# A change to a kernel

A Trainium2 kernel in raw Bass. Each change is traced through the code before it is run; then its result is given, and at the end why.

## The inputs

From the reference program:

~~~python
kernel_name = 'mk_decoder_preln_d2_seqx_r4_246d3b'
~~~

The reference program's inputs, by name, type and shape:

~~~text
x: float32 [4, 1024, 256]
ctx_1024: float32 [4, 77, 256]
fside_BxS2_0: float32 [4, 77]
mask_BxS2_bk0: bool [4, 77]
mask_BxS2_ff1: float32 [4, 77]
L0_attn_Wq: float32 [256, 256]
L0_attn_bq: float32 [256]
L0_attn_Wk: float32 [256, 256]
L0_attn_bk: float32 [256]
L0_attn_Wv: float32 [256, 256]
L0_attn_bv: float32 [256]
L0_attn_Wo: float32 [256, 256]
L0_attn_bo: float32 [256]
L0_attn_rel_W: float32 [3, 512]
L0_attn_rel_b: float32 [3]
L0_attn_logical_bias: float32 [16, 3]
L0_attn_gate_W: float32 [16, 256]
L0_attn_gate_b: float32 [16]
L0_xattn_Wq_w: float32 [256, 256]
L0_xattn_Wq_b: float32 [256]
L0_xattn_Wkv_w: float32 [512, 256]
L0_xattn_Wkv_b: float32 [512]
L0_xattn_out_w: float32 [256, 256]
L0_xattn_out_b: float32 [256]
L0_ffn_w_gate: float32 [1024, 256]
L0_ffn_w_up: float32 [1024, 256]
L0_ffn_w_down: float32 [256, 1024]
L1_attn_Wq: float32 [256, 1024]
L1_attn_Wk: float32 [256, 1024]
L1_attn_Wv: float32 [256, 1024]
L1_attn_Wb: float32 [256, 8]
L1_attn_Wa: float32 [256, 8]
L1_attn_A_log: float32 [8]
L1_attn_dt_bias: float32 [8]
L1_attn_Wg: float32 [256, 1024]
L1_attn_o_norm_w: float32 [128]
L1_attn_Wo: float32 [1024, 256]
L1_attn_W_fc: float32 [256, 1024]
L1_attn_W_proj: float32 [1024, 256]
L1_xattn_wq: float32 [256, 256]
L1_xattn_wk: float32 [256, 256]
L1_xattn_wv: float32 [256, 256]
L1_xattn_ln_gamma: float32 [256]
L1_xattn_ln_beta: float32 [256]
L1_xattn_dense_w: float32 [256, 256]
L1_xattn_dense_b: float32 [256]
L1_ffn_Wq: float32 [256, 256]
L1_ffn_Wk_c: float32 [256, 64]
L1_ffn_Wv_c: float32 [256, 64]
L1_ffn_Wk: float32 [64, 256]
L1_ffn_Wv: float32 [64, 256]
L1_ffn_Wo: float32 [256, 256]
L1_ffn_W_shared_in: float32 [256, 1024]
L1_ffn_W_shared_out: float32 [512, 256]
L1_ffn_W1_shared: float32 [256, 1024]
L1_ffn_W2_experts: float32 [8, 512, 256]
L1_ffn_Wg_gate: float32 [256, 2]
L1_ffn_We_gate: float32 [256, 8]
L1_ffn_group_bias: float32 [2]
L1_ffn_expert_bias: float32 [8]
L1_ffn_norm1_w: float32 [256]
L1_ffn_norm2_w: float32 [256]
~~~

## The kernel

This version passes the check below. Parts that the changes do not touch are left out, as marked.

~~~python
import numpy as np
from contextlib import ExitStack
import concourse.bass as bass
from concourse import mybir
F32 = mybir.dt.float32
BF16 = mybir.dt.bfloat16
ALU = mybir.AluOpType
ACT = mybir.ActivationFunctionType
AX = mybir.AxisListType
P = 128
B, S, D = 4, 1024, 256
T = B * S
TILES = T // P
TPB = S // P
KD = D // P
NH = 16
HD = D // NH
# ... lines 18 to 20 left out
class Link:
    def __init__(self, eng, sem, per, turn=None):
        self.eng, self.sem, self.per, self.turn, self.n = eng, sem, per, turn, 0
    def __call__(self, ins):
        self.n += 1
        ins.then_inc(self.sem, 1)
        self.eng.wait_ge(self.sem, self.n if self.turn is None else self.turn * self.per + self.n)
    def alone(self, ins, passed):
        self.n += 1
        ins.then_inc(self.sem, 1)
        hold(self.eng, passed, self.sem, self.n if self.turn is None else self.turn * self.per + self.n)
    def done(self):
        assert self.turn is None or self.n == self.per, (self.n, self.per)
def hold(eng, passed, sem, value):
    eng.wait_ge(sem, value)
    eng.sem_inc(passed, 1)
class Room:
    def __init__(self, nc, ctx, stage):
        self.nc, self.ctx, self.stage, self.sems = nc, ctx, stage, []
        ctx.callback(self.leave)
        self.passed = self.sem("passed")
    def sb(self, name, shape, dt=F32):
        return self.ctx.enter_context(self.nc.sbuf_tensor(f"{self.stage}_{name}", shape, dt))
    def ps(self, name, shape, dt=F32):
        return self.ctx.enter_context(self.nc.psum_tensor(f"{self.stage}_{name}", shape, dt))
    def sem(self, name):
        self.sems.append(self.nc.alloc_semaphore(f"{self.stage}_{name}"))
        return self.sems[-1]
    def leave(self):
        self.nc.all_engine_barrier()
        self.nc.clear_and_free_semaphores(self.sems)
        self.nc.all_engine_barrier()
def rows_in(w):
    return w.rearrange("(c p) n -> p c n", p=P)
# ... lines 55 to 254 stand in the diff
    ROWS = SPLIT * HD
    NT = 2
    STREAM = NT * NH
    BODIES = TILES // NT
    PER = TPB // NT
    BUF = 4
    LAG = 2
    PUT = LAG + GR
    with ExitStack() as ctx:
        r = Room(nc, ctx, "attn0")
        ident = r.sb("ident", [P, P])
        kt = r.sb("kt", [ROWS, NH, S], BF16)
        qt = r.sb("qt", [ROWS, 2, NH, P], BF16)
        vs = r.sb("vs", [P, NB, D])
        v32 = r.sb("v32", [P, NB, NH, 32])
        lj = r.sb("lj", [P, 3, S])
        aux = r.sb("aux", [P, 4, 4 + 3 * NH])
# ... lines 272 to 279 left out
        row = r.sb("row", [P, 2, D])
        sc = [r.ps(f"s{n}", [P, 2, 512]) for n in range(2)]
        tp = [r.ps(f"tp{n}", [P, 4, P]) for n in range(2)]
        op = [r.ps(f"op{n}", [P, GR, P]) for n in range(2)]
        names = ("id_in consts k_in0 k_in1 k_in2 k_in3 v_in v_ready lj_in q_in0 q_in1 aux_in0 aux_in1 aux_in2 aux_in3 q_free "
                 "ex_done sum_done ln_done rel_done "
                 "u_done mix_done ns_done qk_done exp_done tp_done pt_done pv_done os_done ot_done row_done out0 out1 chain")
        m = {n: r.sem(n) for n in names.split()}
        block = ctx.enter_context(nc.Block())
        def bodies(eng):
            yield 0, 0, 0
            with eng.Fori(0, B - 1) as b:
# ... lines 292 to 298 left out
        final = lambda v, z: isinstance(v, int) and tile(v, z) == TILES - 1
        def need(eng, name, value):
            if not isinstance(value, int) or value > 0:
                eng.wait_ge(m[name], value)
# ... lines 303 to 305 left out
        def _(sp):
            def queries(j, z):
                for slot in range(SPLIT):
                    sp.dma_start(qt[slot * HD:(slot + 1) * HD, z],
                                 d["q3"][Q_PART[slot], :, bass.ds(j * P, P)].rearrange("(h e) t -> e h t", e=HD)
                                 ).then_inc(m[f"q_in{z}"], 16)
            def gates(j, s):
                sp.dma_start(aux[:, s], d["aux"][bass.ds(j * P, P), :]).then_inc(m[f"aux_in{s}"], 16)
            def keys(b, g):
                for slot in range(SPLIT):
                    sp.dma_start(kt[slot * HD:(slot + 1) * HD, g * GR:(g + 1) * GR],
                                 d["k3"][K_PART[slot], g * GR * HD:(g + 1) * GR * HD, bass.ds(b * S, S)]
                                 .rearrange("(h e) t -> e h t", e=HD)).then_inc(m[f"k_in{g}"], 16)
            def values(b):
                sp.dma_start(vs[:], d["v0"][bass.ds(b * S, S), :].rearrange("(n p) c -> p n c", p=P)).then_inc(m["v_in"], 16)
            def relations(b):
                sp.dma_start(lj[:], d["ljd"][:, bass.ds(b * S, S)].partition_broadcast(P)).then_inc(m["lj_in"], 16)
            def next_tile(j, y):
                hold(sp, r.passed, m["q_free"], j - 1)
                queries(j, y % 2)
                if not isinstance(j, int) or j + 1 < TILES:
                    gates(j + 1, (y + 1) % 4)
            gates(0, 0)
            relations(0)
            sp.dma_start(ident[:], d["ident"]).then_inc(m["id_in"], 16)
# ... lines 331 to 334 left out
            gates(1, 1)
            queries(1, 1)
            gates(2, 2)
            with sp.Fori(0, B - 1) as b:
# ... lines 339 to 346 left out
                for g in range(GR):
                    hold(sp, r.passed, m["qk_done"], b * TPB * NH + (TPB - 1) * NH + (g + 1) * GR)
# ... lines 349 to 353 left out
        def _(pool):
            pool.memset(v32[:, :, :, HD + 1:], 0.0)
            pool.memset(v32[:, :, :, HD:HD + 1], 1.0).then_inc(m["consts"], 1)
            pool.wait_ge(m["consts"], 1)
# ... lines 358 to 365 left out
            for v, k, b in bodies(pool):
                for x in range(STREAM):
# ... lines 368 to 374 left out
                    pool.tensor_scalar(u[:, x % 4], rel[:, z % 2, 1], aux[:, s, 4 + NH + h:5 + NH + h],
                                       aux[:, s, 4 + 2 * NH + h:5 + 2 * NH + h], ALU.mult, ALU.add).then_inc(m["u_done"], 1)
# ... lines 377 to 379 left out
        def _(dve):
            dve.sem_inc(m["ns_done"], 4)
            dve.sem_inc(m["row_done"], 1)
# ... lines 383 to 385 left out
            def mix(v, k, x):
# ... lines 387 to 390 left out
                dve.scalar_tensor_tensor(u[:, x % 4], rel[:, z % 2, 0], aux[:, slot_of(k, z), 4 + h:5 + h], u[:, x % 4], ALU.mult, ALU.add
                                         ).then_inc(m["mix_done"], 1)
            def score(v, x):
                dve.wait_ge(m["mix_done"], head(v, x) + 1)
                dve.wait_ge(m["qk_done"], head(v, x) + 1)
# ... lines 396 to 406 left out
            def normalise(v, z):
                link = Link(dve, m["chain"], 1, tile(v, z))
# ... lines 409 to 412 left out
                dve.tensor_tensor(row[:, z % 2].rearrange("p (h e) -> p h e", e=HD), o[:, :, 0:HD],
                                  rs[:].rearrange("p (h o) -> p h o", o=1).to_broadcast([P, NH, HD]), ALU.mult).then_inc(m["row_done"], 1)
# ... lines 415 to 425 left out
        def _(act):
            act.preload_act_table_set("natural_log_exp_and_others")
            def relation(v, k, z, b, n):
# ... lines 429 to 434 left out
                c, sign, bias = ((0, 1.0, 0), (1, 1.0, 1), (0, -1.0, 3), (2, 1.0, 2))[n]
# ... lines 436 to 438 left out
            def relation_log(v, z):
                act.wait_ge(m["sum_done"], tile(v, z) * 2 + 2)
                act.activation(rel[:, z % 2], rel[:, z % 2], ACT.Ln, bias=1.0).then_inc(m["ln_done"], 1)
            def relation_end(v, z):
                act.wait_ge(m["ln_done"], tile(v, z) + 1)
                act.activation(rel[:, z % 2], rel[:, z % 2], ACT.Exp, scale=-1.0).then_inc(m["rel_done"], 1)
            def copies(v, y):
                if y % GR == 0:
                    act.wait_ge(m["pv_done"], v * (STREAM // GR) + y // GR + 1)
                for k in range(2):
                    act.wait_ge(m["tp_done"], head(v, y) * 2 + k + 1 + 2 * BUF)
                    act.activation(pt[:, y % (2 * GR), 4 * k:4 * k + 4], tp[k][:], ACT.Copy).then_inc(m["pt_done"], 1)
            def evacuate(v, z):
                act.wait_ge(m["pv_done"], tile(v, z) * GR + GR + 2)
                need(act, "ot_done", tile(v, z))
                act.activation(os_[:], op[z % 2][:], ACT.Copy).then_inc(m["os_done"], 1)
            def store(v, z):
                act.wait_ge(m["row_done"], tile(v, z) + 2)
# ... lines 457 to 484 left out
        def _(pe):
            pe.wait_ge(m["id_in"], 16)
            pe.sem_inc(m["pv_done"], 2)
            pe.sem_inc(m["tp_done"], 2 * BUF)
# ... lines 489 to 511 left out
                        need(pe, "row_done", tile(v, g // GR))
# ... lines 513 to 521 left out
            def turn(v, z):
                pe.wait_ge(m["os_done"], tile(v, z) + 1)
                for g in range(GR):
                    ins = pe.transpose(op[z % 2][:, g], os_[:, g], ident[:])
                ins.then_inc(m["ot_done"], 1)
# ... lines 527 to 540 left out
def stage_mid0(nc, d):
    SK = 77
    GR = 4
    with ExitStack() as ctx:
        r = Room(nc, ctx, "mid0")
        ident = r.sb("ident", [P, P])
        wo, wq, wk, wv = [r.sb(n, [P, KD, D]) for n in ("wo", "wq", "wk", "wv")]
        wx = r.sb("wx", [P, GR, D])
        bo, bx = r.sb("bo", [P, D]), r.sb("bx", [P, D])
        bq, bk, bks = r.sb("bq", [P, KD]), r.sb("bk", [P, KD]), r.sb("bks", [P, KD])
# ... lines 551 to 561 left out
        st, mv = r.sb("st", [P, 2, 6]), r.sb("mv", [P, 2, 2])
        var, rstd, half, eps = [r.sb(n, [P, 2]) for n in ("var", "rstd", "half", "eps")]
        xn, xt, qt = r.sb("xn", [P, 2, D]), r.sb("xt", [P, 2, D]), r.sb("qt", [P, 2, D])
# ... lines 565 to 569 left out
        ps = [r.ps(f"ps{z}", [P, 2, D]) for z in range(2)]
# ... lines 571 to 577 left out
        LOADS = 17
        def pairs(eng, before, after=None):
# ... lines 580 to 590 left out
        def _(sp):
# ... lines 592 to 603 left out
            def load(p):
                for z in range(2):
                    hold(sp, r.passed, e["free"][z], p + 1)
                    sp.dma_start(a[:, z], d["attn"][bass.ds((p * 2 + z) * P, P), :]).then_inc(e["in"][z], 16)
                    sp.dma_start(x[:, z], d["x"][bass.ds((p * 2 + z) * P, P), :]).then_inc(e["in"][z], 16)
# ... lines 609 to 623 left out
        def _(pool):
# ... lines 625 to 629 left out
            def root(p):
                for z in range(2):
                    pool.wait_ge(e["mv"][z], p + 1)
                    pool.tensor_tensor(var[:, z:z + 1], mv[:, z, 1:2], eps[:, z:z + 1], ALU.add).then_inc(m["pchain"], 1)
                    pool.wait_ge(m["pchain"], p * 2 + z + 1)
                    pool.tensor_tensor(rstd[:, z:z + 1], var[:, z:z + 1], half[:, z:z + 1], ALU.pow).then_inc(e["rstd"][z], 1)
# ... lines 636 to 640 left out
        def _(dve):
            dve.wait_ge(m["w_in"], 16 * 15)
            dve.tensor_scalar(bks[:], bk[:], HD ** -0.5, None, ALU.mult).then_inc(m["consts"], 1)
# ... lines 644 to 672 left out
            def norm(p):
                for z in range(2):
                    dve.wait_ge(e["rstd"][z], p + 1)
                    dve.tensor_scalar(xn[:, z], x1[:, z], mv[:, z, 0:1], rstd[:, z:z + 1], ALU.subtract, ALU.mult).then_inc(e["xn"][z], 1)
# ... lines 677 to 709 left out
        def _(act):
            act.wait_ge(m["w_in"], 16 * 15)
            act.wait_ge(m["consts"], 2)
            def context(b):
# ... lines 714 to 716 left out
                for c in range(KD):
                    act.activation(kt[:, c], ps[0][:, 0, c * SK:(c + 1) * SK], ACT.Identity, bias=bks[:, c:c + 1],
                                   scale=HD ** -0.5).then_inc(m["kv_done"], 1)
# ... lines 720 to 755 left out
        def _(pe):
# ... lines 757 to 806 left out
            def turn(p, z):
                pe.wait_ge(e["pr"][z], p + 1)
                if z:
                    pe.wait_ge(e["pt_c"][0], p + 1)
                for h in range(NH):
                    ins = pe.transpose(sc[0:SK, h // GR, (h % GR) * P:(h % GR + 1) * P], pr[:, z, h], ident[:])
                ins.then_inc(e["pt_mm"][z], 1)
# ... lines 814 to 851 left out
def stage_ffn0(nc, d):
    INNER = 1024
    KI = INNER // P
    ROUND = 12582912.0
    with ExitStack() as ctx:
        r = Room(nc, ctx, "ffn0")
        identb = r.sb("identb", [P, P], BF16)
        ident = r.sb("ident", [P, P])
# ... lines 860 to 864 left out
        st, mv = r.sb("st", [P, 2, 6]), r.sb("mv", [P, 2, 2])
        var, rstd, half, eps = [r.sb(n, [P, 2]) for n in ("var", "rstd", "half", "eps")]
        xn = r.sb("xn", [P, 2, D])
# ... lines 868 to 875 left out
        tp = [r.ps(f"tp{z}", [P, KI, P], BF16) for z in range(2)]
# ... lines 877 to 881 left out
        PAIRS = TILES // 2
# ... lines 883 to 887 left out
        def _(sp):
# ... lines 889 to 892 left out
            def load(p):
                for z in range(2):
                    hold(sp, r.passed, e["free"][z], p + 1)
                    hold(sp, r.passed, e["kept"][z], p)
                    sp.dma_start(x[:, z], d["x2"][bass.ds((p * 2 + z) * P, P), :]).then_inc(e["in"][z], 16)
# ... lines 898 to 915 left out
                    pool.tensor_tensor(var[:, z:z + 1], mv[:, z, 1:2], eps[:, z:z + 1], ALU.add).then_inc(m["pchain"], 1)
                    pool.wait_ge(m["pchain"], p * 2 + z + 1)
                    pool.tensor_tensor(rstd[:, z:z + 1], var[:, z:z + 1], half[:, z:z + 1], ALU.pow).then_inc(e["rstd"][z], 1)
# ... lines 919 to 1050 left out
DK = 128
GD = GH * DK
def stage_gdn_in(nc, d):
    NC = 3 * GD // 512
    with ExitStack() as ctx:
        r = Room(nc, ctx, "gin")
        ident = r.sb("ident", [P, P])
# ... lines 1058 to 1060 left out
        st, mv = r.sb("st", [P, 2, 6]), r.sb("mv", [P, 2, 2])
        va, rstd = r.sb("va", [P, 2, 2]), r.sb("rstd", [P, 2, 2])
        half = r.sb("half", [P, 2 * GH])
        ssq, junk = r.sb("ssq", [P, 2]), r.sb("junk", [P, 2, D])
        xn, xt = r.sb("xn", [P, 2, D]), r.sb("xt", [P, 2, KD, P])
# ... lines 1066 to 1069 left out
        tp = [r.ps(f"tp{z}", [P, KD, P]) for z in range(2)]
# ... lines 1071 to 1076 left out
        PAIRS = TILES // 2
# ... lines 1078 to 1083 left out
        def _(sp):
# ... lines 1085 to 1088 left out
            def load(p):
                for z in range(2):
                    hold(sp, r.passed, e["free"][z], p + 1)
                    sp.dma_start(x[:, z], d["x3"][bass.ds((p * 2 + z) * P, P), :]).then_inc(e["in"][z], 16)
# ... lines 1093 to 1111 left out
                    pool.tensor_tensor(rstd[:, z, 0:1], va[:, z, 0:1], half[:, 0:1], ALU.pow).then_inc(e["rstd"][z], 1)
# ... lines 1113 to 1144 left out
                    dve.tensor_scalar(xn[:, z], xn[:, z], rstd[:, z, 1:2], None, ALU.mult).then_inc(e["xn"][z], 1)
# ... lines 1146 to 1218 left out
def stage_gdn_core(nc, d):
# ... lines 1220 to 1225 left out
    with ExitStack() as ctx:
        r = Room(nc, ctx, "core")
        ident = r.sb("ident", [P, P])
# ... lines 1229 to 1235 left out
        qk = r.sb("qk", [P, 2, 2, GH, DK])
# ... lines 1237 to 1247 left out
        st, sd = r.sb("S", [P, GH, DK]), r.sb("Sd", [P, GH, DK])
# ... lines 1249 to 1261 left out
        def need(eng, name, value):
            if not isinstance(value, int) or value > 0:
                eng.wait_ge(m[name], value)
# ... lines 1265 to 1570 left out
        def _(pe):
# ... lines 1572 to 1580 left out
            for c, q, a, x in steps(pe):
                def turn(k):
                    y = x + 2
                    if k == 0:
                        pause(pe, f"qk_in{y % 2}", (a - y) * 8 + 16 * (y // 2) + 16)
                    if k < 2:
                        need(pe, "at_done", (a - 1) * 4 + k + 3)
                    else:
                        need(pe, "kq_c", a * 4 + k - 1)
                    for h in range(2):
                        pe.transpose(pa[k % 2][:, 2 * h], qk[:, y % 2, 1, 2 * k + h], ident[:])
                        ins = pe.transpose(pa[k % 2][:, 2 * h + 1], qk[:, y % 2, 0, 2 * k + h], ident[:])
                    ins.then_inc(m["tr_done"], 1)
# ... lines 1594 to 1603 left out
                def product(l):
# ... lines 1605 to 1743 left out
def stage_gdn_out(nc, d):
    FF = 1024
    KF = FF // P
    PAIRS = TILES // 2
    with ExitStack() as ctx:
        r = Room(nc, ctx, "gout")
        ident = r.sb("ident", [P, P])
# ... lines 1751 to 1754 left out
        st, mv = r.sb("st", [P, 2, 6]), r.sb("mv", [P, 2, 2])
        va, rstd = r.sb("va", [P, 2, 3]), r.sb("rstd", [P, 2, 3])
        half = r.sb("half", [P, GH])
        ssq, junk = r.sb("ssq", [P, 2, 2]), r.sb("junk", [P, 2, 2, D])
        xk, xin, xn, xt, xm, mn, mt, base, y = [r.sb(n, [P, 2, D]) for n in "xk xin xn xt xm mn mt base y".split()]
        sq = r.sb("sq", [P, 2, GD])
        no, ro = r.sb("no", [P, 2, GH]), r.sb("ro", [P, 2, GH])
        gate, ff = r.sb("gate", [P, 2, GD]), r.sb("ff", [P, 2, FF])
        ot, ft = r.sb("ot", [P, 2, GD]), r.sb("ft", [P, 2, FF])
        ps = [r.ps(f"ps{z}", [P, 2, 512]) for z in range(2)]
# ... lines 1765 to 1776 left out
        def _(sp):
# ... lines 1778 to 1781 left out
            def load(p):
                for z in range(2):
                    hold(sp, r.passed, e["x_free"][z], 2 * p + 2)
                    sp.dma_start(x[:, z], d["x3"][bass.ds((p * 2 + z) * P, P), :]).then_inc(e["x_in"][z], 16)
                for z in range(2):
                    hold(sp, r.passed, e["o_free"][z], p + 1)
                    sp.dma_start(o[:, z], d["o"][bass.ds((p * 2 + z) * P, P), :]).then_inc(e["o_in"][z], 16)
# ... lines 1789 to 1798 left out
        def _(pool):
            pool.memset(half[:], -0.5).then_inc(m["consts"], 1)
            pool.wait_ge(m["consts"], 1)
            def root(p, signal, done, k):
                for z in range(2):
                    pool.wait_ge(e[signal][z], p + 1)
                    pool.tensor_tensor(rstd[:, z, k:k + 1], va[:, z, k:k + 1], half[:, 0:1], ALU.pow).then_inc(e[done][z], 1)
# ... lines 1806 to 1811 left out
                    pool.sem_inc(e["x_free"][z], 1)
# ... lines 1813 to 1824 left out
                dve.sem_inc(e["x_free"][z], 2)
# ... lines 1826 to 1836 left out
                    dve.sem_inc(e["x_free"][z], 1)
# ... lines 1838 to 1842 left out
                    dve.tensor_scalar(xn[:, z], xin[:, z], rstd[:, z, 1:2], None, ALU.mult).then_inc(e["xn"][z], 1)
# ... lines 1844 to 1903 left out
            def gates(p):
                step(p, "xt_mm", "xt_c", lambda z: act.activation(xt[:, z], ta[z][:, 0], ACT.Copy))
                step(p, "g_mm", "g_c", lambda z: act.activation(wide(gate[:, z]), ps[z][:], ACT.Silu))
# ... lines 1907 to 1936 left out
            def product(dst, left, w, n):
                chunks = w.shape[1]
                for k in range(chunks):
                    ins = pe.matmul(dst, left[:, k * P:(k + 1) * P], w[:, k, n[0]:n[1]],
                                    start=k == 0, stop=k == chunks - 1)
                return ins
# ... lines 1943 to 1992 left out
def stage_lin(nc, d):
    SK = 77
    NZ = 4
    GROUPS = TILES // NZ
# ... lines 1997 to 2000 left out
        ident = r.sb("ident", [P, P])
        wq, wk, wv = [r.sb(n, [P, KD, D]) for n in ("wq", "wk", "wv")]
        lg, lb = r.sb("lg", [P, D]), r.sb("lb", [P, D])
# ... lines 2004 to 2009 left out
        half = r.sb("half", [P, 2])
        x = r.sb("x", [P, NZ, D])
        st, mv = r.sb("st", [P, NZ, 2, 6]), r.sb("mv", [P, NZ, 2, 2])
        va, rs = r.sb("va", [P, NZ, 2]), r.sb("rs", [P, NZ, 2])
        xn, xt, q, qt = [r.sb(n, [P, NZ, D]) for n in ("xn", "xt", "q", "qt")]
        den = r.sb("den", [P, NZ, NH])
        att = r.sb("att", [P, NZ, D])
        tp, mm = [[r.ps(f"{a}{z}", [P, 512]) for z in range(NZ)] for a in ("tp", "mm")]
# ... lines 2018 to 2021 left out
        split = lambda v: v.rearrange("p (c n) -> p c n", n=P)
# ... lines 2023 to 2066 left out
                dve.sem_inc(e["x_free"][z], 1)
# ... lines 2068 to 2104 left out
                def stats(v, z, k, eps, signal):
                    link.alone(dve.bn_stats(st[:, z, k], v), r.passed)
                    link(dve.bn_aggr(mv[:, z, k], st[:, z, k]))
                    dve.tensor_scalar(va[:, z, k:k + 1], mv[:, z, k, 1:2], eps, None, ALU.add).then_inc(e[signal][z], 1)
# ... lines 2109 to 2113 left out
                    dve.tensor_scalar(xn[:, z], x[:, z], mv[:, z, 0, 0:1], rs[:, z, 0:1], ALU.subtract, ALU.mult).then_inc(e["xn"][z], 1)
                    dve.wait_ge(e["xn"][z], p + 1)
                    dve.sem_inc(e["x_free"][z], 1)
# ... lines 2117 to 2166 left out
            def turn(p, signal, src, done):
                for z in range(NZ):
                    pe.wait_ge(e[signal][z], p + 1)
                    for c in range(KD):
                        ins = pe.transpose(tp[z][:, c * P:(c + 1) * P], src[:, z, c * P:(c + 1) * P], ident[:])
                    ins.then_inc(e[done][z], 1)
            def product(p, signal, left, w, n, done):
                for z in range(NZ):
                    pe.wait_ge(e[signal][z], p + 1)
                    for k in range(KD):
                        ins = pe.matmul(mm[z][:, 0:n], left[:, z, k * P:(k + 1) * P], w[:, k], start=k == 0, stop=k == KD - 1)
                    ins.then_inc(e[done][z], 1)
# ... lines 2179 to 2183 left out
def stage_lin_out(nc, d):
    NZ = 4
    GROUPS = TILES // NZ
    with ExitStack() as ctx:
        r = Room(nc, ctx, "linout")
        ident = r.sb("ident", [P, P])
        wd = r.sb("wd", [P, KD, D])
        lg, lb, bd = r.sb("lg", [P, D]), r.sb("lb", [P, D]), r.sb("bd", [P, D])
        half = r.sb("half", [P, 2])
        a, at, x, y, src = [r.sb(n, [P, NZ, D]) for n in ("a", "at", "x", "y", "src")]
        st, mv = r.sb("st", [P, NZ, 2, 6]), r.sb("mv", [P, NZ, 2, 2])
        va, rs = r.sb("va", [P, NZ, 2]), r.sb("rs", [P, NZ, 2])
        tp, mm = [[r.ps(f"{n}{z}", [P, KD, P]) for z in range(NZ)] for n in ("tp", "mm")]
# ... lines 2197 to 2234 left out
                dve.sem_inc(e["x_free"][z], 1)
            with dve.Fori(0, GROUPS) as p:
                link = Link(dve, m["chain"], NZ * (3 + 4 + 2), p)
                def stats(v, z, k, eps, signal):
                    link.alone(dve.bn_stats(st[:, z, k], v), r.passed)
                    link(dve.bn_aggr(mv[:, z, k], st[:, z, k]))
                    dve.tensor_scalar(va[:, z, k:k + 1], mv[:, z, k, 1:2], eps, None, ALU.add).then_inc(e[signal][z], 1)
# ... lines 2242 to 2253 left out
                    dve.sem_inc(e["x_free"][z], 1)
# ... lines 2255 to 2284 left out
def stage_pre1(nc, d):
    G = 4
    W = G * P
    DC = D // 4
    HALVES = S // W
    GROUPS = B * HALVES
    with ExitStack() as ctx:
        r = Room(nc, ctx, "pre1")
        ident = r.sb("ident", [P, P])
        wq = [r.sb(f"wq{n}", [P, KD, D]) for n in range(2)]
        wc = r.sb("wc", [P, KD, 2 * DC])
        wk = [r.sb(f"wk{n}", [DC, D]) for n in range(2)]
# ... lines 2297 to 2299 left out
        xt = r.sb("xt", [P, KD, W])
        kvc = r.sb("kvc", [2 * DC, W])
        t1, t2, qf, qr = [r.sb(n, [P, 2, W]) for n in ("t1", "t2", "qf", "qr")]
        parts = r.sb("parts", [P, 2, 3, W], BF16)
        row = r.sb("row", [P, G, D])
        tp = [r.ps(f"tp{n}", [P, KD, P]) for n in range(2)]
        qk = [[r.ps(f"qk{n}_{a}", [P, W]) for a in range(2)] for n in range(2)]
        kvp = r.ps("kvp", [2 * DC, W])
        rowp = r.ps("rowp", [P, D])
# ... lines 2309 to 2344 left out
            dve.sem_inc(m["x_free"], 1)
            dve.sem_inc(m["qk_free"], 2)
# ... lines 2347 to 2356 left out
                    dve.sem_inc(m["qk_free"], 1)
# ... lines 2358 to 2362 left out
                    dve.sem_inc(m["parts_done"], 1)
# ... lines 2364 to 2380 left out
            pe.sem_inc(m["xt_done"], 2)
# ... lines 2382 to 2389 left out
                pe.sem_inc(m["x_free"], 1)
# ... lines 2391 to 2409 left out
def stage_attn1(nc, d):
    NB = S // P
    GR = 4
    W = 512
    QT = W // P
    GC = GR * HD
# ... lines 2416 to 2423 left out
        ident = r.sb("ident", [P, P])
# ... lines 2425 to 2435 left out
        row = r.sb("row", [P, 2, QT, GC])
        mp = [r.ps(f"mp{n}", [P, W]) for n in range(2)]
        st = [r.ps(f"st{n}", [P, 2, W]) for n in range(2)]
# ... lines 2439 to 2527 left out
            def split(v, w):
                it = v * BODY + w
                link = Link(dve, m["schain"], 4, it)
                hold(dve, r.passed, m["nm_mm"], it + 1)
                link(dve.tensor_copy(nf[:], tb[0:GR * QT, 0]))
                dve.wait_ge(m["nt_out"], it * 16)
                link(dve.tensor_copy(nt[:, 0], nf[:]))
                link(dve.tensor_tensor(nr[:], nf[:], nt[:, 0], ALU.subtract))
                link(dve.tensor_copy(nt[:, 1], nr[:]))
                dve.tensor_tensor(nt[:, 2], nr[:], nt[:, 1], ALU.subtract).then_inc(m["nt_done"], 1)
                link.done()
# ... lines 2539 to 2661 left out
def stage_moe(nc, d):
    HID = 512
# ... lines 2664 to 2668 left out
    PAIRS = TILES // 2
# ... lines 2670 to 2673 left out
        ident = r.sb("ident", [P, P])
# ... lines 2675 to 2680 left out
        before = r.sb("before", [P, NE, NE])
        half = r.sb("half", [P, 1])
        a, src, x5, at, xs, x, xt, acc, y = [r.sb(n, [P, 2, D]) for n in "a src x5 at xs x xt acc y".split()]
# ... lines 2684 to 2689 left out
        ps = [[r.ps(f"ps{z}{a_}", [P, HID]) for a_ in range(2)] for z in range(2)]
        tp = [r.ps(f"tp{z}", [P, HID]) for z in range(2)]
# ... lines 2692 to 2729 left out
            def root(p, k, signal, done, z):
                pool.wait_ge(e[signal][z], p + 1)
                pool.tensor_tensor(rs[:, z, k:k + 1], va[:, z, k:k + 1], half[:], ALU.pow).then_inc(e[done][z], 1)
# ... lines 2733 to 2768 left out
            e["chain"] = [r.sem(f"last_chain{z}") for z in range(2)]
# ... lines 2770 to 3028 left out
~~~

## The check

Each version is built for the chip and then run in the instruction-level simulator with its race detector on. The run must end, and the outputs must be finite and agree with the reference within bounds. A version can fail by a data race, a semaphore race, a deadlock, NaN or inf, wrong values, a read of memory that it has not written, or a refusal by the build. The simulator fills memory that was never written with NaN and refuses most reads of bytes that still belong to an earlier tile. The race detector takes semaphore waits and drains, with what follows from them, as order. Queue order serves between TensorE's matmuls and transposes, except in the row-tile case below; on another engine it does not order a compute instruction's write after an earlier compute instruction's read, whatever the distance. It also counts as data races, when nothing orders them, two engines on one PSUM bank and 32-partition quadrant, reads included; two matmuls from different row tiles of one tiling mode into one bank and quadrant; and two Pool instructions in which different Q7 cores both read or both write the same 16 partitions, the cores being counted from each operand's start partition. A wait on an engine's compute instruction covers its earlier compute instructions. Most reads of SBUF or PSUM bytes last written under another tensor's name are refused, padding included.

## Change 1, to the kernel above

~~~diff
--- before.py
+++ after.py
@@ -55,200 +55,279 @@
 def stage_pre0(nc, d):
     G = 4
     W = G * P
-    NR = D + NH + 3
+    GROUPS = T // W
+    N = 4 * GROUPS
+    NR = D + NH + 4
+    NA = 4 + 3 * NH
+    PAIRS = ((1, 0), (2, 0), (2, 1), (0, 1))
     with ExitStack() as ctx:
         r = Room(nc, ctx, "pre0")
         ident = r.sb("ident", [P, P])
         wq, wk = r.sb("wq", [P, KD, D]), r.sb("wk", [P, KD, D])
         wrow = r.sb("wrow", [P, KD, NR])
-        wlj, wld = r.sb("wlj", [P, KD, 3]), r.sb("wld", [P, KD, 3])
+        wlj, wri, wld = r.sb("wlj", [P, KD, 3]), r.sb("wri", [P, KD, 3]), r.sb("wld", [P, KD, 3])
         bq, bk = r.sb("bq", [P, KD]), r.sb("bk", [P, KD])
         bqs = r.sb("bqs", [P, KD])
-        brow = r.sb("brow", [P, NR])
+        brow, brel = r.sb("brow", [P, NR]), r.sb("brel", [P, 3])
         lb = r.sb("lb", [P, 3, NH])
-        x = r.sb("x", [P, G, D])
+        x = r.sb("x", [P, 2, G, D])
         st = r.sb("st", [P, G, 6])
-        mv = r.sb("mv", [P, G, 2])
-        var, rstd, half, eps = [r.sb(n, [P, G]) for n in ("var", "rstd", "half", "eps")]
-        xn = r.sb("xn", [P, G, D])
-        xt = r.sb("xt", [P, KD, W])
-        qf, qr = r.sb("qf", [P, 2, W]), r.sb("qr", [P, 2, W])
-        parts = r.sb("parts", [P, 2, 3, W], BF16)
-        ljs = r.sb("ljs", [3, W])
-        row = r.sb("row", [P, 2, NR])
-        aux = r.sb("aux", [P, 2, 4 + 3 * NH])
-        gate = r.sb("gate", [P, 2, NH])
+        mv = r.sb("mv", [P, 2, G, 2])
+        var, rstd, half, eps = r.sb("var", [P, G]), r.sb("rstd", [P, 2, G]), r.sb("half", [P, G]), r.sb("eps", [P, G])
+        xn = r.sb("xn", [P, 2, G, D])
+        xt = r.sb("xt", [P, 3, KD, W])
+        qf, qr = r.sb("qf", [P, 4, W]), r.sb("qr", [P, 4, W])
+        parts = r.sb("parts", [P, 4, 3, W], BF16)
+        ljs = r.sb("ljs", [3, 2, W])
+        row = r.sb("row", [P, 4, D + NH + NA])
+        gate = r.sb("gate", [P, 4, NH])
         tp = [r.ps(f"tp{n}", [P, KD, P]) for n in range(2)]
-        qk = [r.ps(f"qk{n}", [P, W]) for n in range(2)]
+        qk = [r.ps(f"qk{n}", [P, W]) for n in range(3)]
         ljp = r.ps("ljp", [3, W])
         rowp = [r.ps(f"rowp{n}", [P, NR]) for n in range(2)]
-        w_in, consts, x_in, x_free = r.sem("w_in"), r.sem("consts"), r.sem("x_in"), r.sem("x_free")
-        mv_done, rstd_done, xn_done = r.sem("mv_done"), r.sem("rstd_done"), r.sem("xn_done")
-        tp_done, xt_done, mm_done = r.sem("tp_done"), r.sem("xt_done"), r.sem("mm_done")
-        qk_done, qf_done, qk_free = r.sem("qk_done"), r.sem("qf_done"), r.sem("qk_free")
-        parts_done, parts_out = r.sem("parts_done"), [r.sem(f"parts_out{n}") for n in range(2)]
-        lj_done, lj_free, lj_out = r.sem("lj_done"), r.sem("lj_free"), r.sem("lj_out")
-        row_done, row_free, gate_in, gate_done = r.sem("row_done"), r.sem("row_free"), r.sem("gate_in"), r.sem("gate_done")
-        v_out, aux_out = [[r.sem(f"{a}{n}") for n in range(2)] for a in ("v_out", "aux_out")]
-        aux_done = r.sem("aux_done")
-        chain, pchain = r.sem("chain"), r.sem("pchain")
+        names = ("id_in wq_in wk_in wr_in wrel_in b_in consts pconsts w_ready x_in0 x_in1 st_done mv_done va_done rstd_done xn_done "
+                 "tp_done xt_done qk_done qf_done p0_done qr_done p1_done p2_done lj_mm lj_done row_mm row_done gate_done aux_done "
+                 "parts_out0 parts_out1 parts_out2 parts_out3 lj_out0 lj_out1 v_out0 v_out1 v_out2 v_out3")
+        m = {n: r.sem(n) for n in names.split()}
         block = ctx.enter_context(nc.Block())
-        LOADS = 14
+        def need(eng, name, value):
+            if value > 0:
+                eng.wait_ge(m[name], value)
         @block.sync
         def _(sp):
+            def load(i):
+                need(sp, "xn_done", (i - 1) * G)
+                sp.dma_start(x[:, i % 2], d["x"][i * W:(i + 1) * W, :].rearrange("(s p) c -> p s c", p=P)).then_inc(m[f"x_in{i % 2}"], 16)
+            load(0)
+            sp.dma_start(ident[:], d["ident"]).then_inc(m["id_in"], 16)
+            load(1)
+            sp.dma_start(wq[:], rows_in(d["L0_attn_WqT"])).then_inc(m["wq_in"], 16)
+            for dst, src in ((bq[:], d["L0_attn_bq_cols"]), (bk[:], d["L0_attn_bk_cols"])):
+                sp.dma_start(dst, src).then_inc(m["b_in"], 16)
+            sp.dma_start(wk[:], rows_in(d["L0_attn_WkT"])).then_inc(m["wk_in"], 16)
             for dst, src in (
-                (ident[:], d["ident"]), (wq[:], rows_in(d["L0_attn_WqT"])), (wk[:], rows_in(d["L0_attn_WkT"])),
+                (wlj[:], rows_in(d["L0_attn_rel_WT"][D:2 * D, :])), (wri[:], rows_in(d["L0_attn_rel_WT"][0:D, :])),
+                (brel[:], d["L0_attn_rel_b"].partition_broadcast(P)), (lb[:], d["L0_attn_logical_biasT"].partition_broadcast(P)),
+            ):
+                sp.dma_start(dst, src).then_inc(m["wrel_in"], 16)
+            for dst, src in (
                 (wrow[:, :, 0:D], rows_in(d["L0_attn_WvT"])), (wrow[:, :, D:D + NH], rows_in(d["L0_attn_gate_WT"])),
-                (wrow[:, :, D + NH:NR], rows_in(d["L0_attn_rel_WT"][0:D, :])),
-                (wlj[:], rows_in(d["L0_attn_rel_WT"][D:2 * D, :])),
-                (bq[:], d["L0_attn_bq_cols"]), (bk[:], d["L0_attn_bk_cols"]),
                 (brow[:, 0:D], d["L0_attn_bv"].partition_broadcast(P)),
                 (brow[:, D:D + NH], d["L0_attn_gate_b"].partition_broadcast(P)),
-                (brow[:, D + NH:NR], d["L0_attn_rel_b"].partition_broadcast(P)),
-                (lb[:], d["L0_attn_logical_biasT"].partition_broadcast(P)),
             ):
-                sp.dma_start(dst, src).then_inc(w_in, 16)
-            with sp.Fori(0, T // W) as i:
-                hold(sp, r.passed, x_free, i + 1)
-                sp.dma_start(x[:], d["x"][bass.ds(i * W, W), :].rearrange("(s p) c -> p s c", p=P)).then_inc(x_in, 16)
+                sp.dma_start(dst, src).then_inc(m["wr_in"], 16)
+            load(2)
+            def rows_out(i, s):
+                k = i * G + s
+                sp.wait_ge(m["aux_done"], k + 1)
+                sp.dma_start(d["v0"][k * P:(k + 1) * P, :], row[:, s, 0:D]).then_inc(m[f"v_out{s}"], 16)
+                sp.dma_start(d["aux"][k * P:(k + 1) * P, :], row[:, s, D + NH:]).then_inc(m[f"v_out{s}"], 16)
+            for i in range(GROUPS + 1):
                 for n in range(4):
-                    dst = d["q3"] if n < 2 else d["k3"]
-                    c = n % 2
-                    hold(sp, r.passed, parts_done, i * 4 + n + 1)
-                    sp.dma_start(dst[:, c * P:(c + 1) * P, bass.ds(i * W, W)].rearrange("a p t -> p a t"),
-                                 parts[:, n % 2]).then_inc(parts_out[n % 2], 16)
-                hold(sp, r.passed, lj_done, 2 * i + 2)
-                sp.dma_start(d["ljd"][:, bass.ds(i * W, W)], ljs[:]).then_inc(lj_out, 16)
-                for s in range(G):
-                    hold(sp, r.passed, aux_done, i * G + s + 1)
-                    sp.dma_start(d["v0"][bass.ds(i * W + s * P, P), :], row[:, s % 2, 0:D]).then_inc(v_out[s % 2], 16)
-                    sp.dma_start(d["aux"][bass.ds(i * W + s * P, P), :], aux[:, s % 2]).then_inc(aux_out[s % 2], 16)
-            sp.wait_ge(lj_out, 16 * (T // W))
+                    if i < GROUPS:
+                        dst = d["q3"] if n < 2 else d["k3"]
+                        c = n % 2
+                        sp.wait_ge(m["p2_done"], i * 4 + n + 1)
+                        sp.dma_start(dst[:, c * P:(c + 1) * P, i * W:(i + 1) * W].rearrange("a p t -> p a t"),
+                                     parts[:, n]).then_inc(m[f"parts_out{n}"], 16)
+                    if i > 0:
+                        rows_out(i - 1, n)
+                    if n == 0 and i + 3 < GROUPS:
+                        load(i + 3)
+                if i < GROUPS:
+                    sp.wait_ge(m["lj_done"], i + 1)
+                    sp.dma_start(d["ljd"][:, i * W:(i + 1) * W], ljs[:, i % 2]).then_inc(m[f"lj_out{i % 2}"], 16)
             for n in range(2):
-                sp.wait_ge(v_out[n], 16 * TILES // 2)
-                sp.wait_ge(aux_out[n], 16 * TILES // 2)
-                sp.wait_ge(parts_out[n], 16 * 2 * (T // W))
+                sp.wait_ge(m[f"lj_out{n}"], 16 * GROUPS // 2)
+            for n in range(4):
+                sp.wait_ge(m[f"v_out{n}"], 32 * GROUPS)
+                sp.wait_ge(m[f"parts_out{n}"], 16 * GROUPS)
         @block.gpsimd
         def _(pool):
             pool.memset(eps[:], 1e-5)
-            pool.memset(half[:], -0.5).then_inc(pchain, 1)
-            pool.wait_ge(pchain, 1)
-            with pool.Fori(0, T // W) as i:
-                pool.wait_ge(mv_done, i + 1)
-                pool.tensor_tensor(var[:], mv[:, :, 1], eps[:], ALU.add).then_inc(pchain, 1)
-                pool.wait_ge(pchain, i + 2)
-                pool.tensor_tensor(rstd[:], var[:], half[:], ALU.pow).then_inc(rstd_done, 1)
+            pool.memset(half[:], -0.5).then_inc(m["pconsts"], 1)
+            pool.wait_ge(m["pconsts"], 1)
+            def root(i):
+                pool.wait_ge(m["mv_done"], i * G + G)
+                need(pool, "xn_done", (i - 1) * G)
+                pool.tensor_tensor(var[:], mv[:, i % 2, :, 1], eps[:], ALU.add).then_inc(m["va_done"], 1)
+                pool.wait_ge(m["va_done"], i + 1)
+                pool.tensor_tensor(rstd[:, i % 2], var[:], half[:], ALU.pow).then_inc(m["rstd_done"], 1)
+            def gates(i, s):
+                k = i * G + s
+                pool.wait_ge(m["gate_done"], k + 1)
+                pool.tensor_tensor(row[:, s, NR:].rearrange("p (a h) -> p a h", a=3), lb[:],
+                                   gate[:, s].rearrange("p (o h) -> p o h", o=1).to_broadcast([P, 3, NH]), ALU.mult).then_inc(m["aux_done"], 1)
+            root(0)
+            root(1)
+            pool.wait_ge(m["consts"], 1)
+            for i in range(GROUPS + 1):
+                for n in range(4):
+                    if i > 0:
+                        gates(i - 1, n)
+                    if n == 0 and i + 2 < GROUPS:
+                        root(i + 2)
         @block.vector
         def _(dve):
-            dve.wait_ge(w_in, 16 * 13)
-            for c, (a, b) in enumerate(((1, 0), (2, 0), (2, 1))):
-                dve.tensor_tensor(wld[:, :, c], wlj[:, :, a], wlj[:, :, b], ALU.subtract)
-            dve.tensor_tensor(lb[:, 0:2], lb[:, 0:2], lb[:, 2:3].to_broadcast([P, 2, NH]), ALU.subtract)
-            dve.tensor_scalar(bqs[:], bq[:], HD ** -0.5, None, ALU.mult).then_inc(consts, 1)
-            dve.sem_inc(x_free, 1)
-            dve.sem_inc(qk_free, 2)
-            dve.sem_inc(row_free, 2)
-            dve.sem_inc(lj_free, 1)
-            with dve.Fori(0, T // W) as i:
-                link = Link(dve, chain, 37, i)
-                dve.wait_ge(x_in, i * 16 + 16)
+            def stats(i):
+                dve.wait_ge(m[f"x_in{i % 2}"], 16 * (i // 2) + 16)
+                need(dve, "mv_done", i * G)
                 for s in range(G):
-                    ins = dve.bn_stats(st[:, s], x[:, s])
-                link.alone(ins, r.passed)
+                    dve.bn_stats(st[:, s], x[:, i % 2, s]).then_inc(m["st_done"], 1)
                 for s in range(G):
-                    ins = dve.bn_aggr(mv[:, s], st[:, s])
-                ins.then_inc(mv_done, 1)
-                dve.wait_ge(rstd_done, i + 1)
+                    dve.wait_ge(m["st_done"], i * G + s + 1)
+                    if s == 0:
+                        need(dve, "rstd_done", i - 1)
+                        need(dve, "xn_done", (i - 1) * G)
+                    dve.bn_aggr(mv[:, i % 2, s], st[:, s]).then_inc(m["mv_done"], 1)
+            def norm(i):
+                dve.wait_ge(m["rstd_done"], i + 1)
+                need(dve, "tp_done", (i - 1) * G)
                 for s in range(G):
-                    ins = dve.tensor_scalar(xn[:, s], x[:, s], mv[:, s, 0:1], rstd[:, s:s + 1], ALU.subtract, ALU.mult)
-                    ins.then_inc(xn_done, 1)
-                dve.wait_ge(xn_done, i * G + G)
-                dve.sem_inc(x_free, 1)
+                    dve.tensor_scalar(xn[:, i % 2, s], x[:, i % 2, s], mv[:, i % 2, s, 0:1], rstd[:, i % 2, s:s + 1], ALU.subtract, ALU.mult
+                                      ).then_inc(m["xn_done"], 1)
+            def rest(k):
+                dve.wait_ge(m["p0_done"], k + 1)
+                need(dve, "p1_done", k - 3)
+                need(dve, "p2_done", k - 3)
+                dve.tensor_tensor(qr[:, k % 4], qf[:, k % 4], parts[:, k % 4, 0], ALU.subtract).then_inc(m["qr_done"], 1)
+            def last(k):
+                dve.wait_ge(m["p1_done"], k + 1)
+                dve.tensor_tensor(parts[:, k % 4, 2], qr[:, k % 4], parts[:, k % 4, 1], ALU.subtract).then_inc(m["p2_done"], 1)
+            def relation_row(i):
+                dve.wait_ge(m["lj_mm"], i + 1)
+                need(dve, f"lj_out{i % 2}", 16 * (i // 2))
+                dve.tensor_copy(ljs[:, i % 2], ljp[:]).then_inc(m["lj_done"], 1)
+            def row_sum(i, s):
+                k = i * G + s
+                dve.wait_ge(m["row_mm"], k + 1)
+                need(dve, f"v_out{s}", 32 * i)
+                need(dve, "gate_done", k - 3)
+                dve.tensor_tensor(row[:, s, 0:NR], rowp[s % 2][:], brow[:], ALU.add).then_inc(m["row_done"], 1)
+            stats(0)
+            norm(0)
+            stats(1)
+            dve.wait_ge(m["b_in"], 32)
+            dve.tensor_scalar(bqs[:], bq[:], HD ** -0.5, None, ALU.mult).then_inc(m["consts"], 1)
+            norm(1)
+            dve.wait_ge(m["wrel_in"], 64)
+            for c, (a, b) in enumerate(PAIRS):
+                if c < 3:
+                    dve.tensor_tensor(wld[:, :, c], wlj[:, :, a], wlj[:, :, b], ALU.subtract)
+                dve.tensor_tensor(wrow[:, :, D + NH + c], wri[:, :, a], wri[:, :, b], ALU.subtract)
+                dve.tensor_tensor(brow[:, D + NH + c:D + NH + c + 1], brel[:, a:a + 1], brel[:, b:b + 1], ALU.subtract)
+            dve.tensor_tensor(lb[:, 0:2], lb[:, 0:2], lb[:, 2:3].to_broadcast([P, 2, NH]), ALU.subtract).then_inc(m["w_ready"], 1)
+            dve.wait_ge(m["w_ready"], 1)
+            dve.sem_inc(m["consts"], 1)
+            dve.wait_ge(m["wr_in"], 64)
+            for i in range(GROUPS + 1):
                 for n in range(4):
-                    h = n % 2
-                    dve.wait_ge(qf_done, i * 4 + n + 1)
-                    dve.wait_ge(parts_out[h], i * 32 + 16 * (n // 2))
-                    link(dve.tensor_copy(parts[:, h, 0], qf[:, h]))
-                    link(dve.tensor_tensor(qr[:, h], qf[:, h], parts[:, h, 0], ALU.subtract))
-                    dve.sem_inc(qk_free, 1)
-                    link(dve.tensor_copy(parts[:, h, 1], qr[:, h]))
-                    link(dve.tensor_tensor(parts[:, h, 2], qr[:, h], parts[:, h, 1], ALU.subtract))
-                    dve.sem_inc(parts_done, 1)
-                dve.wait_ge(lj_done, 2 * i + 1)
-                dve.wait_ge(lj_out, i * 16)
-                dve.tensor_copy(ljs[:], ljp[:]).then_inc(lj_done, 1)
-                for s in range(G):
-                    h = s % 2
-                    dve.wait_ge(row_done, i * G + s + 1)
-                    dve.wait_ge(v_out[h], i * 32 + 16 * (s // 2))
-                    dve.wait_ge(aux_out[h], i * 32 + 16 * (s // 2))
-                    link(dve.tensor_tensor(row[:, h], rowp[h][:], brow[:], ALU.add))
-                    dve.sem_inc(gate_in, 1)
-                    link(dve.tensor_tensor(aux[:, h, 0:1], row[:, h, D + NH + 1:D + NH + 2], row[:, h, D + NH:D + NH + 1], ALU.subtract))
-                    link(dve.tensor_tensor(aux[:, h, 1:3], row[:, h, D + NH + 2:D + NH + 3].to_broadcast([P, 2]), row[:, h, D + NH:D + NH + 2], ALU.subtract))
-                    link(dve.tensor_tensor(aux[:, h, 3:4], row[:, h, D + NH:D + NH + 1], row[:, h, D + NH + 1:D + NH + 2], ALU.subtract))
-                    dve.wait_ge(gate_done, i * G + s + 1)
-                    link(dve.tensor_tensor(aux[:, h, 4:].rearrange("p (a h) -> p a h", a=3), lb[:],
-                                           gate[:, h:h + 1].to_broadcast([P, 3, NH]), ALU.mult))
-                    dve.sem_inc(aux_done, 1)
-                    dve.sem_inc(row_free, 1)
-                link.done()
+                    k = i * 4 + n
+                    if i > 0:
+                        row_sum(i - 1, n)
+                    if i + 2 < GROUPS:
+                        if n == 0:
+                            stats(i + 2)
+                        if n == 2:
+                            norm(i + 2)
+                    if 1 <= k < N + 1:
+                        rest(k - 1)
+                    if 2 <= k < N + 2:
+                        last(k - 2)
+                    if n == 3 and i < GROUPS:
+                        relation_row(i)
         @block.scalar
         def _(act):
-            act.wait_ge(consts, 1)
-            with act.Fori(0, T // W) as i:
-                act.wait_ge(mm_done, i)
-                for s in range(G):
-                    act.wait_ge(tp_done, i * G + s + 1)
-                    act.activation(xt[:, :, s * P:(s + 1) * P], tp[s % 2][:], ACT.Copy).then_inc(xt_done, 1)
+            act.preload_act_table_set("sigmoid_and_others")
+            def columns(i, s):
+                act.wait_ge(m["tp_done"], i * G + s + 1)
+                if s == 0:
+                    need(act, "row_mm", (i - 2) * G)
+                    need(act, "qk_done", (i - 2) * 4)
+                    need(act, "lj_mm", i - 2)
+                act.activation(xt[:, i % 3, :, s * P:(s + 1) * P], tp[s % 2][:], ACT.Copy).then_inc(m["xt_done"], 1)
+            def gates(i, s):
+                k = i * G + s
+                act.wait_ge(m["row_done"], k + 1)
+                need(act, "aux_done", k - 3)
+                act.activation(gate[:, s], row[:, s, D:D + NH], ACT.Sigmoid).then_inc(m["gate_done"], 1)
+            def full(k):
+                c, n = k % 2, k % 4
+                act.wait_ge(m["qk_done"], k + 1)
+                need(act, "qr_done", k - 3)
+                if n < 2:
+                    act.activation(qf[:, k % 4], qk[k % 3][:], ACT.Identity, bias=bqs[:, c:c + 1], scale=HD ** -0.5).then_inc(m["qf_done"], 1)
+                else:
+                    act.activation(qf[:, k % 4], qk[k % 3][:], ACT.Identity, bias=bk[:, c:c + 1]).then_inc(m["qf_done"], 1)
+                need(act, f"parts_out{n}", 16 * (k // 4))
+                act.wait_ge(m["qf_done"], k + 1)
+                act.activation(parts[:, k % 4, 0], qf[:, k % 4], ACT.Copy).then_inc(m["p0_done"], 1)
+            def middle(k):
+                act.wait_ge(m["qr_done"], k + 1)
+                act.activation(parts[:, k % 4, 1], qr[:, k % 4], ACT.Copy).then_inc(m["p1_done"], 1)
+            for s in range(G):
+                columns(0, s)
+            act.wait_ge(m["consts"], 1)
+            for i in range(GROUPS + 1):
                 for n in range(4):
-                    c, h = n % 2, n % 2
-                    act.wait_ge(qk_done, i * 4 + n + 1)
-                    act.wait_ge(qk_free, i * 4 + n + 1)
-                    if n < 2:
-                        act.activation(qf[:, h], qk[h][:], ACT.Identity, bias=bqs[:, c:c + 1], scale=HD ** -0.5).then_inc(qf_done, 1)
-                    else:
-                        act.activation(qf[:, h], qk[h][:], ACT.Identity, bias=bk[:, c:c + 1]).then_inc(qf_done, 1)
-                for s in range(G):
-                    h = s % 2
-                    act.wait_ge(gate_in, i * G + s + 1)
-                    act.activation(gate[:, h], row[:, h, D:D + NH], ACT.Sigmoid).then_inc(gate_done, 1)
+                    k = i * 4 + n
+                    if i + 1 < GROUPS and n < 2:
+                        columns(i + 1, 2 * n)
+                        columns(i + 1, 2 * n + 1)
+                    if k < N:
+                        full(k)
+                    if i > 0:
+                        gates(i - 1, n)
+                    if 1 <= k < N + 1:
+                        middle(k - 1)
         @block.tensor
         def _(pe):
-            pe.wait_ge(w_in, 16 * 13)
-            pe.wait_ge(consts, 1)
-            pe.sem_inc(xt_done, 2)
-            with pe.Fori(0, T // W) as i:
-                for s in range(G):
-                    pe.wait_ge(xn_done, i * G + s + 1)
-                    pe.wait_ge(xt_done, i * G + s + 1)
-                    for c in range(KD):
-                        ins = pe.transpose(tp[s % 2][:, c], xn[:, s, c * P:(c + 1) * P], ident[:])
-                    ins.then_inc(tp_done, 1)
-                pe.wait_ge(xt_done, i * G + G + 2)
+            def turn(i, s):
+                pe.wait_ge(m["xn_done"], i * G + s + 1)
+                need(pe, "xt_done", i * G + s - 1)
+                for c in range(KD):
+                    ins = pe.transpose(tp[s % 2][:, c], xn[:, i % 2, s, c * P:(c + 1) * P], ident[:])
+                ins.then_inc(m["tp_done"], 1)
+            def product(i, n):
+                c = n % 2
+                k0 = i * 4 + n
+                w = wq if n < 2 else wk
+                if n == 0:
+                    pe.wait_ge(m["xt_done"], i * G + G)
+                need(pe, "qf_done", k0 - 2)
+                for k in range(KD):
+                    ins = pe.matmul(qk[k0 % 3][:], w[:, k, c * P:(c + 1) * P], xt[:, i % 3, k], start=k == 0, stop=k == KD - 1)
+                ins.then_inc(m["qk_done"], 1)
+            def relation_row(i):
+                need(pe, "lj_done", i)
+                for k in range(KD):
+                    ins = pe.matmul(ljp[:], wld[:, k], xt[:, i % 3, k], start=k == 0, stop=k == KD - 1)
+                ins.then_inc(m["lj_mm"], 1)
+            def rows(i, s):
+                need(pe, "row_done", i * G + s - 1)
+                for k in range(KD):
+                    ins = pe.matmul(rowp[s % 2][:], xt[:, i % 3, k, s * P:(s + 1) * P], wrow[:, k], start=k == 0, stop=k == KD - 1)
+                ins.then_inc(m["row_mm"], 1)
+            pe.wait_ge(m["id_in"], 16)
+            for s in range(G):
+                turn(0, s)
+            pe.wait_ge(m["wq_in"], 16)
+            for i in range(GROUPS + 1):
                 for n in range(4):
-                    w = wq if n < 2 else wk
-                    c = n % 2
-                    if n >= 2:
-                        pe.wait_ge(qf_done, i * 4 + n - 1)
-                    else:
-                        pe.wait_ge(qf_done, i * 4)
-                    for k in range(KD):
-                        ins = pe.matmul(qk[n % 2][:], w[:, k, c * P:(c + 1) * P], xt[:, k], start=k == 0, stop=k == KD - 1)
-                    ins.then_inc(qk_done, 1)
-                pe.wait_ge(lj_done, 2 * i)
-                for k in range(KD):
-                    ins = pe.matmul(ljp[:], wld[:, k], xt[:, k], start=k == 0, stop=k == KD - 1)
-                ins.then_inc(lj_done, 1)
-                for s in range(G):
-                    pe.wait_ge(row_free, i * G + s + 1)
-                    for k in range(KD):
-                        ins = pe.matmul(rowp[s % 2][:], xt[:, k, s * P:(s + 1) * P], wrow[:, k], start=k == 0, stop=k == KD - 1)
-                    if s < G - 1:
-                        ins.then_inc(row_done, 1)
-                ins.then_inc(row_done, 1)
-                pe.wait_ge(row_done, i * G + G)
-                pe.sem_inc(mm_done, 1)
+                    if i < GROUPS:
+                        if i == 0 and n == 2:
+                            pe.wait_ge(m["wk_in"], 16)
+                        product(i, n)
+                    if i > 0:
+                        rows(i - 1, n)
+                    if i + 1 < GROUPS and n < 2:
+                        turn(i + 1, 2 * n)
+                        turn(i + 1, 2 * n + 1)
+                    if i < GROUPS and n == 2:
+                        if i == 0:
+                            pe.wait_ge(m["consts"], 2)
+                            pe.wait_ge(m["wr_in"], 64)
+                        relation_row(i)
 def stage_attn0(nc, d):
     NB = S // P
     GR = 4
~~~

### Trace

1. Hunks in order.
- Constants: GROUPS=8, N=32, NR=276, NA=52, and PAIRS.
- Buffers: x, mv, rstd and xn hold two groups. xt holds three. qf, qr, parts, row and gate hold four. ljs holds two, and wri and brel are new. aux becomes row columns 272:324. qk has three PSUM banks.
- Semaphores: 40 names plus `passed`.
- sp: unrolled, with `load(i)` ahead and `rows_out` one group behind.
- Pool: `root` two groups ahead; the gate product moves here from DVE.
- DVE: stats, norm, rest, last, relation_row, row_sum.
- ACT: table preload, columns, full, middle, gates; the first two bf16 parts are now written here.
- PE: turn, product, relation_row and rows are skewed.

2. Space. PSUM needs tp 2, qk 3, ljp 1 and rowp 2 (1104 B each), which is 8 banks. Could tp0 and tp1 share a bank, being 1 KiB each? The old code already let PE write tp1 while ACT read tp0 and passed a bank-wise check, so they lie in separate banks. SBUF is about 75 KB per partition, far below the limit.

3. Shapes and values.
- `row[:, s, 0:NR]` is 276 wide, equal to rowp and brow. `row[:, s, NR:]` is 48 = 3·16, and the aux DMA takes columns 272:324, which is 52.
- Old aux was r1-r0, r2-r0, r2-r1, r0-r1. PAIRS gives the same four as weight and bias differences, and the first three give wld. Values agree up to fp32 rounding.

4. Setup loads. wrel_in gets four DMAs and is waited at 64. wr_in gets four and is waited at 64. b_in gets two and is waited at 32. All are full totals. DVE writes wrow columns 272..275 while DMAs write 0:272, so the bytes are disjoint. PE waits `consts` ≥ 2 and `wr_in` ≥ 64 before relation_row(0); `rows(0)` comes in the next trip. The second `consts` increment follows `dve.wait_ge(m["w_ready"], 1)`, which covers wld, wrow, brow and lb.

5. Does Pool read lb too early, since it waits only for `consts` ≥ 1, which the bqs write meets? `gates` also waits gate_done. That follows row_done, and row_sum is issued after the w_ready wait. lb is ordered. The two consts increments are ordered by the same wait, so the value 1 has one meaning.

6. x. `load(i)` waits xn_done ≥ 4(i-1), the end of norm(i-2). For i=2 that is 4, and for i=7 it is 24. x_in0 can take load(2) only after norm(0), which follows the wait for 16, so no increments mix.

7. st, mv, var, rstd.
- bn_stats waits mv_done 4i, so the previous aggregation has read st. bn_aggr waits for st_done, rstd_done i-1 and xn_done 4(i-1), covering both readers of mv[i%2].
- Does root(i) overwrite var while the pow of root(i-1) reads it? Its own waits, mv_done 4i+4 and xn_done 4(i-1), do not name that pow. However, DVE issues stats(i) after norm(i-1), and norm(i-1) waits `rstd_done` ≥ i. So mv_done 4i+4 implies that pow has completed. For i=1 the DVE order stats(0), norm(0), stats(1) gives the same.
- rstd[i%2] is protected by xn_done 4(i-1).

8. xn, tp, xt. norm(i) waits tp_done 4(i-1), which is turn(i-2). turn waits xt_done 4i+s-1, the copy that emptied the same tp slot. columns(i,0) waits row_mm 4(i-2), qk_done 4(i-2) and lj_mm i-2, which are all PE readers of group i-3 in xt[i%3]. product(i,0) waits xt_done 4i+4, and rows and relation_row follow it on PE.

9. qk, qf, qr, parts.
- product waits qf_done k-2, the evacuation of k-3 from the same bank of three.
- full(k) waits qr_done k-3. rest(k-4) itself waited p0_done k-3, so both readers of the qf slot are done.
- parts 0 is written after `parts_out{n}` ≥ 16·(k//4). For k=4 that is 16, and for k=31 it is 112.
- middle(k) comes after full(k) on ACT, so that DMA wait precedes it. last(k) waits p1_done k+1 and inherits it.
- rest(k) waits p1_done and p2_done at k-3, both readers of qr[k%4]. last(k) reads its own engine's qr; p1_done follows ACT's wait on qr_done k+1, which closes the read-after-write.
- bqs and bk are covered: DVE waits b_in 32 before the consts increment that ACT waits for.

10. row and gate. row_sum waits row_mm k+1, v_out{s} 32i (both DMAs of every earlier group) and gate_done k-3. ACT waits aux_done k-3 before reusing gate[s]. Pool writes the tail of row after gate_done, hence after the v_out wait. rows waits row_done k-1 for rowp[s%2]. The output DMAs wait aux_done, which carries row_done through gate_done.

11. ljp and ljs. PE waits lj_done i, and DVE waits lj_mm i+1 and lj_out 16·(i//2). The final wait is 64 for four DMAs on each semaphore.

12. Deadlock, first trips. PE turn(0,·) needs norm(0) and ACT columns(0,·), both ahead of the loops. Pool runs root(0) and root(1) before waiting on consts, and norm(1) needs root(1). sp's load(2) needs only norm(0). stats(3) in DVE trip 1 needs load(3), issued after p2_done 1, which last(0) raises at k=2 in trip 0.

13. Middle trip, i=4.
- ACT columns(5,0) needs turn(5,0). That follows product(4,0), needing qf_done 14, and rows(3,0), needing row_done 11. Both belong to trip 3.
- row_sum(3,3) at DVE k=19 needs v_out3 96, from rows_out(2,3), which sp issues after p2_done 16. last(15) supplies that at k=17.
- full(19) needs parts_out3 64, from the same p2_done 16.
- norm(6) at n=2 needs root(6), which Pool reaches after gates(3,0), fed by row_sum(3,0) at n=0. No cycle appears.

14. Last trip, i=8. DVE does row_sum(7,·), rest(31) at k=32 and last(31) at k=33. ACT does middle(31) at k=32. sp trip 7, n=3 waits p2_done 32. last(31) comes after row_sum(7,1), whose v_out1 224 comes from rows_out(6,1), issued at n=1 of the same sp trip. The chain terminates. Final waits are 256 on each v_out (8·32) and 128 on each parts_out (8·16). Every DMA is waited before the clear.

15. Operand rules. Pool touches only SBUF. `sigmoid_and_others` is a set the Trainium skill names, and it says copy and identity are fillers in every set. fp32 matmul outputs are at most 512 columns. DVE operands start at partition 0.

16. Weighing. No fault was found. The riskiest access is root(i) rewriting var with no wait of its own on the earlier pow; norm(i-1)'s `dve.wait_ge(m["rstd_done"], i + 1)`, issued before stats(i), closes it. The next risk is the skewed sp order, which steps 13 and 14 follow through. The version is expected to pass.

Verdict before the run: it passes the check (chance of passing: 88 in 100).

### Result

The version passed the check. It also gave the right result on a Trainium2 chip.

## Why change 1 passed

A near version deadlocked:

~~~text
DeadlockException: Deadlock detected!
simulate(): machine quiescent with 14 timeline(s) still parked — deadlock:
  Core 0: DVE waits for SP, SP waits for DVE.
  The program has branches, so an instruction said to be still to come may never run.
  Core 0: DVE is stuck at I-431 (EventSemaphore, just before kernel.py:175): pre0_x_in0 (Sem110) is 16 and must be >= 32. SP I-70 (DMACopy, kernel.py:100) would add 16, but comes 1 instruction after I-68, where SP is stuck; 2 more instructions would add to it.
  Core 0: 
~~~

From that version to this one:

~~~diff
--- before.py
+++ after.py
@@ -117,4 +117,5 @@
             ):
                 sp.dma_start(dst, src).then_inc(m["wr_in"], 16)
+            load(2)
             def rows_out(i, s):
                 k = i * G + s
@@ -132,6 +133,6 @@
                     if i > 0:
                         rows_out(i - 1, n)
-                    if n == 0 and i + 2 < GROUPS:
-                        load(i + 2)
+                    if n == 0 and i + 3 < GROUPS:
+                        load(i + 3)
                 if i < GROUPS:
                     sp.wait_ge(m["lj_done"], i + 1)
~~~

The place where this version could most easily have broken is the distance by which SP's loads run ahead of DVE. In trip i at n == 0, DVE runs `stats(i + 2)`, which needs `load(i + 2)`. SP reaches its load in trip i only after `sp.wait_ge(m["p2_done"], i * 4 + n + 1)`, and `last` raises that value on DVE two sub-steps later.

In the near version `load(2)` was issued in SP's trip 0, behind the wait for p2_done 1. DVE stood at `stats(2)`, with `pre0_x_in0` at 16 and needing 32. `last(0)` comes at k = 2, after that wait, so each engine waited for the other. The message names DVE, SP and this value. That SP's stuck I-68 is the p2_done wait is likely, since the semaphore is not printed.

Here `load(2)` stands before SP's loop, and the loop issues `load(i + 3)`. So `load(2)` needs only xn_done 4 from `norm(0)`. `load(i + 2)` is issued in trip i-1 after p2_done 4(i-1)+1, which `last(4i-4)` raises at k = 4i-2, before DVE's trip i. The rule comes from the code: both engines take their instructions in order.

The trace in hindsight. The forecast was right. Step 12 decided it: "sp's load(2) needs only norm(0)", and `stats(3)` gets `load(3)` after p2_done 1, which `last(0)` raises in trip 0. 

The middle trip in step 13 did not follow a load. Recounted, `stats(6)` at i = 4 needs `load(6)`, issued in SP's trip 3 after p2_done 13. `last(12)` raises that at k = 14, before k = 16. Step 16 ranked the rewrite of `var` first, while the near run broke at the loads.

The pass settles for the simulator the inference in step 2 about separate banks for tp0 and tp1, and the end of the SP chains in steps 13 and 14. The chip run gave the right result.

To carry over. When a software-pipelined kernel has one engine issue loads between waits on another engine's later results, check for the first and a middle trip that the load a stage needs is issued before any wait that only work behind that stage can satisfy.
